# A change to a kernel

A Trainium2 kernel in Tile for eight cores. Each change is traced through the code before it is run; then its result is given, and at the end why.

## The inputs

From the reference program:

~~~python
kernel_name = 'mk_conv_seq_d2_conv_nchw256_b52492'
def setup_float32(seed: int = 0):
    np.random.seed(seed)
    _w = jnp.asarray
    def _rec_inputs():
        import jax
        import jax.numpy as jnp
        _gk = jax.random.key(0)
        x = -0.0005207 + 1.001 * jax.random.normal(jax.random.fold_in(_gk, 1), (2, 256, 64, 64), jnp.float32)
        return x
    x = _rec_inputs()
    def _L0_conv_setup():
        import jax, jax.numpy as jnp
        import numpy as np
        C = 256
        NUM_HEADS = 4
        REDUCTION = 4
        RED = C // REDUCTION
        HEAD_DIM = RED // NUM_HEADS
        SCALE = HEAD_DIM ** (-0.5)
        LN_EPS = 1e-05
        key = jax.random.key(0)
        ks = jax.random.split(key, 9)
        B, H, W = (2, 64, 64)
        x = jax.random.normal(ks[0], (B, C, H, W), dtype=jnp.float32)
        norm_w = jnp.ones((C,), jnp.float32)
        norm_b = jnp.zeros((C,), jnp.float32)
        qkv_w = jax.random.normal(ks[1], (3 * RED, C), jnp.float32) * C ** (-0.5)
        out_w = jax.random.normal(ks[2], (C, RED), jnp.float32) * RED ** (-0.5)
        conv1_w = jax.random.normal(ks[3], (C // 2, C), jnp.float32) * C ** (-0.5)
        conv1_b = jax.random.normal(ks[4], (C // 2,), jnp.float32) * 0.01
        conv2_w = jax.random.normal(ks[5], (1, C // 2), jnp.float32) * (C // 2) ** (-0.5)
        conv2_b = jax.random.normal(ks[6], (1,), jnp.float32) * 0.01
        gamma = jnp.ones((1,), jnp.float32) * 0.5
        return {'x': x, 'norm_w': norm_w, 'norm_b': norm_b, 'qkv_w': qkv_w, 'out_w': out_w, 'conv1_w': conv1_w, 'conv1_b': conv1_b, 'conv2_w': conv2_w, 'conv2_b': conv2_b, 'gamma': gamma}
    _L0_conv_all = _L0_conv_setup()
    _L0_conv_in = {k: v for k, v in _L0_conv_all.items() if k in ('norm_w', 'norm_b', 'qkv_w', 'out_w', 'conv1_w', 'conv1_b', 'conv2_w', 'conv2_b', 'gamma', )}
    del _L0_conv_all
    def _L1_conv_setup():
        import jax, jax.numpy as jnp
        import numpy as np
        HEADS = 4
        key = jax.random.key(0)
        ks = jax.random.split(key, 5)
        return {'x': jax.random.normal(ks[0], (2, 256, 64, 64), dtype=jnp.float32), 'w_qkv': jax.random.normal(ks[1], (768, 256), dtype=jnp.float32) * 0.02, 'b_qkv': jax.random.normal(ks[2], (768,), dtype=jnp.float32) * 0.02, 'w_out': jax.random.normal(ks[3], (256, 256), dtype=jnp.float32) * 0.02, 'b_out': jax.random.normal(ks[4], (256,), dtype=jnp.float32) * 0.02}
    _L1_conv_all = _L1_conv_setup()
    _L1_conv_in = {k: v for k, v in _L1_conv_all.items() if k in ('w_qkv', 'b_qkv', 'w_out', 'b_out', )}
    del _L1_conv_all
    return {
        "x": x,
        "L0_conv_norm_w": _L0_conv_in["norm_w"],
        "L0_conv_norm_b": _L0_conv_in["norm_b"],
        "L0_conv_qkv_w": _L0_conv_in["qkv_w"],
        "L0_conv_out_w": _L0_conv_in["out_w"],
        "L0_conv_conv1_w": _L0_conv_in["conv1_w"],
        "L0_conv_conv1_b": _L0_conv_in["conv1_b"],
        "L0_conv_conv2_w": _L0_conv_in["conv2_w"],
        "L0_conv_conv2_b": _L0_conv_in["conv2_b"],
        "L0_conv_gamma": _L0_conv_in["gamma"],
        "L1_conv_w_qkv": _L1_conv_in["w_qkv"],
        "L1_conv_b_qkv": _L1_conv_in["b_qkv"],
        "L1_conv_w_out": _L1_conv_in["w_out"],
        "L1_conv_b_out": _L1_conv_in["b_out"],
    }
def setup_inputs():
    return {k: jnp.asarray(v).astype(jnp.bfloat16) for k, v in setup_float32(0).items()}
~~~

## The kernel

This version passes the check below.

~~~python
from concourse import bass, mybir
from concourse.dve_ops import TENSOR_TENSOR_REDUCE
from concourse.masks import make_identity
from concourse.kernels.custom_comms.mesh import tile_mesh_allgather_device
BF = mybir.dt.bfloat16
F32 = mybir.dt.float32
ACT = mybir.ActivationFunctionType
ALU = mybir.AluOpType
AX = mybir.AxisListType
GROUPS = [list(range(8))]
class InOrder:
    def __init__(self, tc, engine):
        self._tc, self._engine = tc, engine
    def __getattr__(self, name):
        f = getattr(self._engine, name)
        def call(*a, **k):
            return self._tc.keep_in_program_order(f(*a, **k))
        return call
def input_shard_spec():
    return {}
def kernel(tc, ins, outs):
    nc = tc.nc
    x = ins["x"][:, :, :, :]
    out = outs[0][:, :, :, :]
    xr = x.rearrange("b (j p) h w -> b p j (h w)", p=128)
    outr = out.rearrange("b (j p) h w -> b p j (h w)", p=128)
    with (
        tc.sbuf_pool(name="const", bufs=1) as cp,
        tc.sbuf_pool(name="work", bufs=2) as wp,
        tc.psum_pool(name="ps", bufs=2) as pp,
    ):
        pe, dve, act = InOrder(tc, nc.tensor), InOrder(tc, nc.vector), InOrder(tc, nc.scalar)
        pid = nc.sync.partition_id()
        nc.scalar.preload_act_table_set("exp_and_others")
        def misc(shape, dt, name):
            return pp.tile(shape, dt, name=name, tag="misc", bufs=2)
        xall = cp.tile([128, 8, 2, 512], BF, name="xall")
        xown = cp.tile([128, 2, 512], BF, name="xown")
        def xch(b, j):
            return xall[:, j, :, :] if b == 0 else xown[:]
        def load_chunk(b, j):
            off = ((pid + j) % 8) * 512 if j else pid * 512
            nc.sync.dma_start(out=xch(b, j), in_=xr[b, :, :, bass.ds(off, 512)])
        wq0 = cp.tile([96, 2, 256], BF, name="wq0")
        nc.scalar.dma_start(out=wq0[:], in_=ins["L0_conv_qkv_w"].rearrange("(t p) c -> p t c", p=96))
        nwb = cp.tile([96, 256], BF, name="nwb")
        nc.scalar.dma_start(out=nwb[:], in_=ins["L0_conv_norm_w"][:].partition_broadcast(96))
        nbb = cp.tile([96, 256], BF, name="nbb")
        nc.scalar.dma_start(out=nbb[:], in_=ins["L0_conv_norm_b"][:].partition_broadcast(96))
        for j in range(8):
            load_chunk(0, j)
        load_chunk(1, 0)
        ident = cp.tile([128, 128], BF, name="ident")
        make_identity(nc, ident[:])
        mhalf = cp.tile([128, 4], F32, name="mhalf")
        nc.gpsimd.memset(mhalf[:], -0.5)
        zero = cp.tile([128, 512], BF, name="zero")
        dve.memset(zero[:], 0.0)
        pw = pp.tile([128, 2, 512], F32, name="s", tag="s", bufs=2)
        for i in range(9):
            pe.matmul(pw[:, i % 2, :], zero[:, 0:128], zero[:], start=True, stop=True)
        gam = cp.tile([128, 1], BF, name="gam")
        ow0 = cp.tile([128, 2, 64], BF, name="ow0")
        c1 = cp.tile([128, 256], BF, name="c1")
        b1 = cp.tile([128, 1], BF, name="b1")
        w2 = cp.tile([128, 1], BF, name="w2")
        b2 = cp.tile([128, 1], BF, name="b2")
        wqk = cp.tile([128, 3, 2, 256], BF, name="wqk")
        bq1 = cp.tile([128, 3, 2], BF, name="bq1")
        wo = cp.tile([128, 2, 4, 2, 64], BF, name="wo")
        bo = cp.tile([128, 2], BF, name="bo")
        def late_loads():
            ld = nc.sync.dma_start
            ld(out=gam[:], in_=ins["L0_conv_gamma"][:].partition_broadcast(128))
            ld(out=ow0[:], in_=ins["L0_conv_out_w"].rearrange("(t p) r -> p t r", p=128))
            ld(out=c1[:], in_=ins["L0_conv_conv1_w"][:, :])
            ld(out=b1[:], in_=ins["L0_conv_conv1_b"][:].unsqueeze(1))
            ld(out=w2[:], in_=ins["L0_conv_conv2_w"].rearrange("a o -> o a"))
            ld(out=b2[:], in_=ins["L0_conv_conv2_b"][:].partition_broadcast(128))
            wsrc = ins["L1_conv_w_qkv"].rearrange("(q e s d) c -> e d s q c", q=2, e=2, s=3)
            bsrc = ins["L1_conv_b_qkv"].rearrange("(q e s d) -> e d s q", q=2, e=2, s=3)
            for e in range(2):
                for s in range(3):
                    ld(out=wqk[64 * e:64 * e + 64, s], in_=wsrc[e, :, s])
                    ld(out=bq1[64 * e:64 * e + 64, s, :], in_=bsrc[e, :, s, :])
            for dup in range(2):
                for t in range(2):
                    ld(out=wo[:, t, :, dup, :], in_=ins["L1_conv_w_out"][128 * t:128 * t + 128, :].rearrange("p (h r) -> p h r", h=4))
            ld(out=bo[:], in_=ins["L1_conv_b_out"].rearrange("(t p) -> p t", p=128))
        w1 = cp.tile([96, 2, 256], F32, name="w1")
        wm = cp.tile([96, 2], F32, name="wm")
        wc = cp.tile([96, 2, 256], BF, name="wc")
        wT = cp.tile([128, 2, 193], BF, name="wT")
        dve.memset(wT[:, :, 128:129], 1.0 / 256)
        kT0 = cp.tile([128, 8, 512], BF, name="kT0")
        v00 = cp.tile([128, 32, 4, 17], BF, name="v00")
        pay0 = cp.tile([128, 784], BF, name="kv1")
        gat0 = cp.tile([128, 8, 784], BF, name="kv1g")
        qT = [cp.tile([128, 2, 512], BF, name=f"qT{b}") for b in range(2)]
        stg = [cp.tile([128, 4, 4, 32], BF, name=f"stg{i}") for i in range(2)]
        padm = cp.tile([96, 4, 32], BF, name="padm")
        hm = cp.tile([128, 2], F32, name="hm")
        def kdst(b, j):
            return kT0[:, j, :] if b == 0 else pay0[:, 0:512]
        def vdst(b, j):
            return v00[:, 4 * j:4 * j + 4, :, :] if b == 0 else pay0[:, 512:784].rearrange("p (k h d) -> p k h d", k=4, h=4)
        def k_l0(b, mt):
            i, k = divmod(mt, 4)
            return kT0[:, i, 128 * k:128 * k + 128] if b == 0 else gat0[:, i, 128 * k:128 * k + 128]
        def v_l0(b, mt, h):
            i, k = divmod(mt, 4)
            return v00[:, mt, h, :] if b == 0 else gat0[:, i, 512 + 68 * k + 17 * h:512 + 68 * k + 17 * h + 17]
        for i in range(2):
            dve.memset(stg[i][:], 0.0)
        dve.memset(padm[:], 0.0)
        dve.memset(v00[:, :, :, 16:17], 0.25)
        dve.memset(vdst(1, 0)[:, :, :, 16:17], 0.25)
        dve.tensor_reduce(hm[:], ident[:].rearrange("p (a e d) -> p e a d", a=2, e=2), axis=AX.XY, op=ALU.add)
        for t in range(2):
            dve.custom_op(TENSOR_TENSOR_REDUCE, out=w1[:, t, :], in0=wq0[:, t, :], in1=nwb[:], s0=0.0, s1=1.0, accum_out=wm[:, t:t + 1])
        dve.tensor_scalar_mul(wm[:], wm[:], 1.0 / 256)
        for t in range(2):
            dve.tensor_scalar(wc[:, t, :], w1[:, t, :], wm[:, t:t + 1], None, op0=ALU.subtract)
        xsq00 = wp.tile([128, 2, 512], BF, name="xsq", bufs=1)
        act.activation(xsq00[:], xch(0, 0), ACT.Square)
        pt = misc([128, 2, 192], BF, "pt")
        for ct in range(2):
            for t in range(2):
                pe.transpose(pt[:, ct, 96 * t:96 * t + 96], wc[:, t, 128 * ct:128 * ct + 128], ident[:96, :96])
        dve.tensor_copy(wT[:, :, 0:128], pt[:, :, 64:192])
        act.copy(wT[:, :, 129:193], pt[:, :, 0:64])
        bcol = cp.tile([96, 2], F32, name="bcol")
        bcolb = cp.tile([96, 2], BF, name="bcolb")
        bqc = cp.tile([128, 2], F32, name="bqc")
        brow = cp.tile([128, 64], F32, name="brow")
        def bias_q():
            for t in range(2):
                dve.custom_op(TENSOR_TENSOR_REDUCE, out=w1[:, t, :], in0=wq0[:, t, :], in1=nbb[:], s0=0.0, s1=1.0, accum_out=bcol[:, t:t + 1])
            dve.tensor_copy(bcolb[:], bcol[:])
            dve.tensor_copy(padm[0:64, :, 0:16], ident[0:64, 0:64].rearrange("p (h d) -> p h d", h=4))
            pb = pp.tile([128, 1], F32, name="pbq", tag="acc", bufs=2)
            pe.matmul(pb[:], padm[:].rearrange("p h e -> p (h e)"), bcolb[:, 0:1], start=True, stop=True)
            dve.tensor_scalar(bqc[:], hm[:], pb[:, 0:1], None, op0=ALU.mult)
            dve.tensor_scalar_mul(hm[:], hm[:], 4.0)
        def bias_v():
            bb = cp.tile([96, 128], BF, name="bb")
            dve.tensor_copy(bb[:], bcol[:, 1:2].to_broadcast([96, 128]))
            pb = misc([128, 96], F32, "pb")
            pe.matmul(pb[:], bb[:], ident[:96, :96], start=True, stop=True)
            dve.tensor_copy(brow[:], pb[:, 32:96])
        def chunk_gen(b, j, xsq=None):
            first = xsq is not None
            xc = xch(b, j)
            if not first:
                xsq = wp.tile([128, 2, 512], BF, name="xsq", bufs=1)
                dve.tensor_mul(xsq[:], xc, xc)
            if j == 0:
                pq = pp.tile([128, 4, 64], F32, name="pq0", tag="acc" if first else "misc", bufs=2)
                for blk in range(4):
                    for ct in range(2):
                        pe.matmul(pq[:, blk, :], xc[:, ct, 128 * blk:128 * blk + 128], wT[:, ct, 129:193], start=(ct == 0), stop=(ct == 1))
                if not first:
                    sq = wp.tile([128, 4, 64], F32, name="sq", bufs=1)
                    dve.tensor_copy(sq[:], pq[:])
                    pq = sq
            yield
            pkv = misc([128, 4, 128], F32, "pkv")
            for blk in range(4):
                for ct in range(2):
                    pe.matmul(pkv[:, blk, :], xc[:, ct, 128 * blk:128 * blk + 128], wT[:, ct, 0:128], start=(ct == 0), stop=(ct == 1))
                if blk == 1:
                    yield
            yield
            pst = misc([128, 4, 2], F32, "pst")
            for i, src in enumerate((xc, xsq)):
                for blk in range(4):
                    for ct in range(2):
                        pe.matmul(pst[:, blk, i:i + 1], src[:, ct, 128 * blk:128 * blk + 128], wT[:, ct, 128:129], start=(ct == 0), stop=(ct == 1))
            sx = wp.tile([128, 4], F32, name="sx")
            dve.tensor_copy(sx[:], pst[:, :, 0])
            msq = wp.tile([128, 4], F32, name="msq")
            dve.scalar_tensor_tensor(msq[:], sx[:], 16.0, sx[:], op0=ALU.mult, op1=ALU.mult)
            var = wp.tile([128, 4], F32, name="var")
            dve.scalar_tensor_tensor(var[:], pst[:, :, 1], 16.0, msq[:], op0=ALU.mult, op1=ALU.subtract)
            dve.tensor_scalar(var[:], var[:], 0.0, 16e-5, op0=ALU.max, op1=ALU.add)
            rst = wp.tile([128, 4], F32, name="rst")
            nc.gpsimd.tensor_tensor(rst[:], var[:], mhalf[:], op=ALU.pow)
            rb = rst[:].unsqueeze(2).unsqueeze(3).to_broadcast([128, 4, 4, 16])
            yield
            def staged(i, src):
                dve.tensor_mul(stg[i][:, :, :, 0:16], src.rearrange("p k (h d) -> p k h d", h=4), rb)
            def turned(i):
                pt = misc([128, 512], BF, "ptk") if i or not first else pp.tile([128, 512], BF, name="ptk", tag="acc", bufs=2)
                for blk in range(4):
                    pe.transpose(pt[:, 128 * blk:128 * blk + 128], stg[i][:, blk, :, :].rearrange("p h d -> p (h d)"), ident[:])
                return pt
            def masked(pt, e):
                dve.tensor_scalar(qT[b][:, e, :], pt[:], hm[:, e:e + 1], bqc[:, e:e + 1], op0=ALU.mult, op1=ALU.add)
            if first:
                bias_q()
            if j == 0:
                staged(0, pq[:])
                ptq = turned(0)
            staged(1, pkv[:, :, 0:64])
            if first:
                masked(ptq, 0)
            else:
                dve.tensor_mul(vdst(b, j)[:, :, :, 0:16], pkv[:, :, 64:128].rearrange("p k (h d) -> p k h d", h=4), rb)
            yield
            ptk = turned(1)
            dve.tensor_copy(kdst(b, j), ptk[:])
            if first:
                masked(ptq, 1)
                dve.tensor_mul(vdst(b, j)[:, :, :, 0:16], pkv[:, :, 64:128].rearrange("p k (h d) -> p k h d", h=4), rb)
            elif j == 0:
                yield
                masked(ptq, 0)
                masked(ptq, 1)
        def share0():
            with tc.collective(replica_groups=GROUPS, shared_outs=[gat0[:]], sems=1) as cc:
                (recv,) = cc.sems
                n = cc.remote_dma_broadcast_einops(gat0[:], pay0[:], remote_sem=recv, repeat="R p f -> S p R f")
                cc.wait_inc(recv, n, acquire=[gat0[:]])
        o0 = {}
        acc0 = {}
        def s_l0(b, mt, hp):
            s = pp.tile([128, 2, 512], F32, name="s", tag="s", bufs=2)
            for e in range(2):
                r = slice(64 * e, 64 * e + 64)
                pe.matmul(s[:, e, :], k_l0(b, mt)[r, :], qT[b][r, hp, :], start=True, stop=True)
            return s
        def exp_(s, scale):
            p = wp.tile([128, 2, 512], BF, name="p", tag="p", bufs=4)
            act.activation(p[:], s[:], ACT.Exp, scale=scale)
            return p
        def av_l0(b, mt, hp, p):
            if mt == 0 and hp == 0:
                acc0[b] = pp.tile([128, 4, 4, 17], F32, name="acc0", tag="acc", bufs=2)
            acc = acc0[b]
            for e in range(2):
                h = 2 * e + hp
                for blk in range(4):
                    pe.matmul(acc[:, blk, h, :], p[:, e, 128 * blk:128 * blk + 128], v_l0(b, mt, h),
                                     start=(mt == 0 and hp == 0 and e == 0 and blk == 0), stop=(mt == 31), skip_group_check=True)
            if mt == 31 and hp == 1:
                rs = wp.tile([128, 4, 4], F32, name="rs0")
                dve.reciprocal(rs[:], acc[:, :, :, 16])
                on = wp.tile([128, 4, 4, 16], F32, name="on0")
                dve.tensor_mul(on[:], acc[:, :, :, 0:16], rs[:].unsqueeze(3).to_broadcast([128, 4, 4, 16]))
                o0[b] = on
        owT = cp.tile([64, 2, 128], BF, name="owT")
        c1T = cp.tile([128, 2, 128], BF, name="c1T")
        wqT = cp.tile([128, 3, 2, 2, 128], BF, name="wqT")
        woT = cp.tile([128, 4, 2, 128], BF, name="woT")
        bvrow = cp.tile([128, 256], F32, name="bvrow")
        def weights_gen():
            dve.tensor_scalar_mul(ow0[:], ow0[:], gam[:, 0:1])
            yield
            jobs = []
            pt = misc([64, 2, 128], BF, "pto")
            for t in range(2):
                pe.transpose(pt[:, t, :], ow0[:, t, :], ident[:])
            dve.tensor_copy(owT[:], pt[:])
            yield
            wf = wqT[:].rearrange("p s q t o -> p (s q t) o")
            wof = woT[:].rearrange("p h t c -> p (h t) c")
            jobs.append((c1T[:], [c1[:, 128 * t:128 * t + 128] for t in range(2)]))
            for sq in range(6):
                jobs.append((wf[:, 2 * sq:2 * sq + 2, :], [wqk[:, sq // 2, sq % 2, 128 * t:128 * t + 128] for t in range(2)]))
            for h in range(4):
                jobs.append((wof[:, 2 * h:2 * h + 2, :], [wo[:, t, h, :, :].rearrange("p e r -> p (e r)") for t in range(2)]))
            for dst, srcs in jobs:
                pt = misc([128, 2, 128], BF, "ptw")
                for k, src in enumerate(srcs):
                    pe.transpose(pt[:, k, :], src, ident[:])
                dve.tensor_copy(dst, pt[:])
                yield
            bvb = cp.tile([128, 2, 128], BF, name="bvb")
            dve.tensor_copy(bvb[:], bq1[:, 2, :].unsqueeze(2).to_broadcast([128, 2, 128]))
            yield
            pbv = misc([128, 256], F32, "pbv")
            for q in range(2):
                pe.matmul(pbv[:, 128 * q:128 * q + 128], bvb[:, q, :], ident[:], start=True, stop=True)
            dve.tensor_copy(bvrow[:], pbv[:])
            yield
            bias_v()
        dyn = {}
        def dyn_gen(b):
            pd = misc([128, 512], F32, "pd")
            for ct in range(2):
                pe.matmul(pd[:], c1T[:, ct, :], xch(b, 0)[:, ct, :], start=(ct == 0), stop=(ct == 1))
            d1 = wp.tile([128, 512], BF, name="d1", bufs=1)
            dve.tensor_scalar(d1[:], pd[:], b1[:, 0:1], 0.0, op0=ALU.add, op1=ALU.max)
            yield
            pdy = misc([128, 4], F32, "pdy")
            for blk in range(4):
                pe.matmul(pdy[:, blk:blk + 1], d1[:, 128 * blk:128 * blk + 128], w2[:], start=True, stop=True)
            dy = wp.tile([128, 4], F32, name="dy")
            dve.tensor_scalar(dy[:], pdy[:], b2[:, 0:1], None, op0=ALU.add)
            dyn[b] = dy
        x1 = [cp.tile([128, 2, 512], BF, name=f"x1{b}") for b in range(2)]
        q1 = [cp.tile([128, 2, 512], BF, name=f"q1{b}") for b in range(2)]
        pay = [cp.tile([128, 2064], BF, name=f"pay{b}") for b in range(2)]
        qs = [cp.tile([128, 8, 2, 8, 8], BF, name=f"qs{b}") for b in range(2)]
        qr = [cp.tile([128, 8, 2, 8, 8], BF, name=f"qr{b}") for b in range(2)]
        gat = [cp.tile([128, 8, 2064], BF, name=f"gat{b}") for b in range(2)]
        def l1_init(b):
            nc.gpsimd.memset(pay[b][:, 1024:2064].rearrange("p (k h d) -> p k h d", k=4, h=4)[:, :, :, 64:65], 1.0)
        def l0_out(b):
            ob = wp.tile([128, 4, 64], BF, name="ob")
            on = o0[b][:].rearrange("p k h d -> p k (h d)")
            dve.tensor_add(on, on, brow[:].unsqueeze(1).to_broadcast([128, 4, 64]))
            dve.tensor_mul(ob[:], on, dyn[b][:].unsqueeze(2).to_broadcast([128, 4, 64]))
            yield
            pt = misc([64, 512], BF, "pto0")
            for blk in range(4):
                pe.transpose(pt[:, 128 * blk:128 * blk + 128], ob[:, blk, :], ident[:])
            oT = wp.tile([64, 512], BF, name="oT0")
            dve.tensor_copy(oT[:], pt[:])
            yield
            for t in range(2):
                px = misc([128, 512], F32, "px")
                pe.matmul(px[:], owT[:, t, :], oT[:], start=True, stop=False)
                pe.matmul(px[:], ident[:], xch(b, 0)[:, t, :], start=False, stop=True)
                th = wp.tile([128, 512], F32, name="th", bufs=1)
                act.activation(th[:], px[:], ACT.Tanh, scale=0.5)
                dve.tensor_scalar(x1[b][:, t, :], th[:], 0.5, 0.5, op0=ALU.mult, op1=ALU.add)
                yield
        def l1_proj(b):
            for q in range(2):
                pk = misc([128, 512], F32, "pk")
                for ct in range(2):
                    pe.matmul(pk[:], wqT[:, 1, q, ct, :], x1[b][:, ct, :], start=(ct == 0), stop=(ct == 1))
                dve.tensor_copy(pay[b][:, 512 * q:512 * q + 512], pk[:])
                yield
            wv = wqT[:, 2]
            pv4 = pay[b][:, 1024:2064].rearrange("p (k h d) -> p k h d", k=4, h=4)
            for k2 in range(2):
                pv = misc([128, 2, 256], F32, "pv")
                for kk in range(2):
                    blk = 2 * k2 + kk
                    for ct in range(2):
                        pe.matmul(pv[:, kk, :].rearrange("p (q o) -> p q o", q=2), x1[b][:, ct, 128 * blk:128 * blk + 128],
                                         wv[:, :, ct, :], start=(ct == 0), stop=(ct == 1))
                dve.tensor_add(pv4[:, 2 * k2:2 * k2 + 2, :, 0:64], pv[:].rearrange("p k (h d) -> p k h d", h=4),
                                     bvrow[:].rearrange("p (h d) -> p h d", h=4).unsqueeze(1).to_broadcast([128, 2, 4, 64]))
                yield
            for q in range(2):
                pq = misc([128, 512], F32, "pq")
                for ct in range(2):
                    pe.matmul(pq[:], wqT[:, 0, q, ct, :], x1[b][:, ct, :], start=(ct == 0), stop=(ct == 1))
                dve.tensor_scalar(qs[b][:, :, q, :, :].rearrange("p S i o -> p o S i"),
                                        pq[:].rearrange("p (o S i) -> p o S i", o=8, S=8), bq1[:, 0, q:q + 1], None, op0=ALU.add)
                yield
            with tc.collective(replica_groups=GROUPS, shared_outs=[gat[b][:], qr[b][:]], sems=1) as cc:
                (recv,) = cc.sems
                i1 = cc.remote_dma_broadcast_einops(gat[b][:], pay[b][:], remote_sem=recv, repeat="R p f -> S p R f")
                i2 = cc.remote_dma_broadcast_einops(qr[b][:].rearrange("p R q i o -> p R (q i o)"), qs[b][:].rearrange("p S q i o -> p S (q i o)"),
                                                    remote_sem=recv, rearrange="R p S f -> S p R f")
                cc.wait_inc(recv, i1 + i2, acquire=[gat[b][:], qr[b][:]])
        def l1_recv(b):
            for q in range(2):
                dve.tensor_copy(q1[b][:, q, :].rearrange("p (i R o) -> p i R o", i=8, R=8),
                                      qr[b][:, :, q, :, :].rearrange("p R i o -> p i R o"))
        y = [cp.tile([128, 2, 512], BF, name=f"y{b}") for b in range(2)]
        yg = {}
        acc1 = {}
        ob1 = {}
        def s_l1(b, q, mt):
            r, blk = divmod(mt, 4)
            s = pp.tile([128, 2, 512], F32, name="s", tag="s", bufs=2)
            for e in range(2):
                w = slice(64 * e, 64 * e + 64)
                pe.matmul(s[:, e, :], gat[b][w, r, 512 * q + 128 * blk:512 * q + 128 * blk + 128],
                                 q1[b][w, q, :], start=True, stop=True)
            return s
        def av_l1(b, q, mt, p):
            r, blk = divmod(mt, 4)
            if mt == 0:
                acc1[b, q] = [pp.tile([128, 4, 65], F32, name="acc1", tag="acc", bufs=2) for e in range(2)]
                if q == 0:
                    ob1[b] = wp.tile([128, 4, 4, 64], BF, name="ob1", bufs=1)
            accs = acc1[b, q]
            for e in range(2):
                vo = 1024 + blk * 260 + (2 * q + e) * 65
                for nb in range(4):
                    pe.matmul(accs[e][:, nb, :], p[:, e, 128 * nb:128 * nb + 128], gat[b][:, r, vo:vo + 65],
                                     start=(mt == 0 and nb == 0), stop=(mt == 31), skip_group_check=True)
            if mt == 31:
                for e in range(2):
                    rs = wp.tile([128, 4], F32, name="rs1")
                    dve.reciprocal(rs[:], accs[e][:, :, 64])
                    dve.tensor_mul(ob1[b][:, 2 * q + e, :, :], accs[e][:, :, 0:64], rs[:].unsqueeze(2).to_broadcast([128, 4, 64]))
        def l1_out(b):
            ob = ob1[b]
            for t in range(2):
                for e in range(2):
                    py = misc([128, 4, 64], F32, "py")
                    for h in range(4):
                        pe.matmul(py[:], woT[64 * e:64 * e + 64, h, t, :], ob[64 * e:64 * e + 64, h, :, :],
                                         start=(h == 0), stop=(h == 3))
                    pos = lambda a: a[:, t, :].rearrange("p (k e d) -> p k e d", k=4, e=2)[:, :, e, :]
                    dve.scalar_tensor_tensor(pos(y[b]), py[:], bo[:, t:t + 1], pos(x1[b]), op0=ALU.add, op1=ALU.add)
            yg[b] = cp.tile([128, 8, 1024], BF, name="yg")
            tile_mesh_allgather_device(tc, yg[b][:], y[b][:].rearrange("p t n -> p (t n)"), "R p f -> S p R f", replica_groups=GROUPS)
            for t in range(2):
                nc.sync.dma_start(out=outr[b, :, t, :].rearrange("p (r n) -> p r n", r=8),
                                  in_=yg[b][:].rearrange("p r (t n) -> p r t n", t=2)[:, :, t, :])
        groups = []
        for b in range(2):
            for mt in range(32):
                for hp in range(2):
                    groups.append((lambda b=b, mt=mt, hp=hp: s_l0(b, mt, hp), lambda p, b=b, mt=mt, hp=hp: av_l0(b, mt, hp, p), 1.0))
        for b in range(2):
            for q in range(2):
                for mt in range(32):
                    groups.append((lambda b=b, q=q, mt=mt: s_l1(b, q, mt), lambda p, b=b, q=q, mt=mt: av_l1(b, q, mt, p), 0.125))
        fill = {}
        def at(g, f):
            fill.setdefault(g, []).append(f)
        def spread(g, gen, step=1):
            def piece(g):
                def f():
                    if next(gen, at) is not at:
                        fill.setdefault(g + step, []).insert(0, piece(g + step))
                return f
            at(g, piece(g))
        def chain(*gens):
            for gen in gens:
                yield from gen
                yield
        for j in range(1, 8):
            spread(max(0, 8 * j - 9), chunk_gen(0, j))
        at(0, late_loads)
        spread(18, chunk_gen(1, 0))
        at(26, share0)
        spread(27, chain(weights_gen(), dyn_gen(0)), 2)
        spread(84, chain(dyn_gen(1)))
        for b in range(2):
            at(60 + 64 * b, lambda b=b: l1_init(b))
            spread(67 + 64 * b, chain(l0_out(b), l1_proj(b)))
        at(110, lambda: l1_recv(0))
        at(176, lambda: l1_recv(1))
        at(193, lambda: l1_out(0))
        for _ in chunk_gen(0, 0, xsq00):
            pass
        N = len(groups)
        ss = {g: groups[g][0]() for g in range(2)}
        for g in range(N):
            p = exp_(ss.pop(g), groups[g][2])
            if g + 2 < N:
                ss[g + 2] = groups[g + 2][0]()
            groups[g][1](p)
            for f in fill.get(g, []):
                f()
        l1_out(1)
~~~

## The check

Each version is built for the chip and then run in the instruction-level simulator with its race detector on. The run must end, and the outputs must be finite and agree with the reference within bounds. A version can fail by a data race, a semaphore race, a deadlock, NaN or inf, wrong values, a read of memory that it has not written, or a refusal by the build. The simulator fills memory that was never written with NaN and refuses most reads of bytes that still belong to an earlier tile. Tile gives a tile its slot at its first write; tiles of one tag take their slots in the order in which the code first writes them, while other ready work may be reordered; a deadlock over slots is found when the kernel is built.

## Change 1, to the kernel above

~~~diff
--- before.py
+++ after.py
@@ -96,10 +96,11 @@
         v00 = cp.tile([128, 32, 4, 17], BF, name="v00")
         pay0 = cp.tile([128, 784], BF, name="kv1")
         gat0 = cp.tile([128, 8, 784], BF, name="kv1g")
-        qT = [cp.tile([128, 2, 512], BF, name=f"qT{b}") for b in range(2)]
-        stg = [cp.tile([128, 4, 4, 32], BF, name=f"stg{i}") for i in range(2)]
+        qT = [cp.tile([128, 3, 512], BF, name=f"qT{b}") for b in range(2)]
+        stg = [cp.tile([128, 4, 4, 32], BF, name=f"stg{i}") for i in range(3)]
         padm = cp.tile([96, 4, 32], BF, name="padm")
-        hm = cp.tile([128, 2], F32, name="hm")
+        hm4 = cp.tile([128, 4], F32, name="hm4")
+        hm = cp.tile([128, 3], F32, name="hm")
         def kdst(b, j):
             return kT0[:, j, :] if b == 0 else pay0[:, 0:512]
         def vdst(b, j):
@@ -110,18 +111,20 @@
         def v_l0(b, mt, h):
             i, k = divmod(mt, 4)
             return v00[:, mt, h, :] if b == 0 else gat0[:, i, 512 + 68 * k + 17 * h:512 + 68 * k + 17 * h + 17]
-        for i in range(2):
+        for i in range(3):
             dve.memset(stg[i][:], 0.0)
         dve.memset(padm[:], 0.0)
         dve.memset(v00[:, :, :, 16:17], 0.25)
         dve.memset(vdst(1, 0)[:, :, :, 16:17], 0.25)
-        dve.tensor_reduce(hm[:], ident[:].rearrange("p (a e d) -> p e a d", a=2, e=2), axis=AX.XY, op=ALU.add)
+        dve.tensor_reduce(hm4[:], ident[:].rearrange("p (h d) -> p h d", h=4), axis=AX.X, op=ALU.add)
+        dve.tensor_copy(hm[:, 1:3], hm4[:].rearrange("p (a e) -> p e a", a=2)[:, 1, :])
+        dve.tensor_add(hm[:, 0:1], hm4[:, 0:1], hm4[:, 2:3])
         for t in range(2):
             dve.custom_op(TENSOR_TENSOR_REDUCE, out=w1[:, t, :], in0=wq0[:, t, :], in1=nwb[:], s0=0.0, s1=1.0, accum_out=wm[:, t:t + 1])
         dve.tensor_scalar_mul(wm[:], wm[:], 1.0 / 256)
         for t in range(2):
             dve.tensor_scalar(wc[:, t, :], w1[:, t, :], wm[:, t:t + 1], None, op0=ALU.subtract)
-        xsq00 = wp.tile([128, 2, 512], BF, name="xsq", bufs=1)
+        xsq00 = wp.tile([128, 2, 512], BF, name="xsq", bufs=2)
         act.activation(xsq00[:], xch(0, 0), ACT.Square)
         pt = misc([128, 2, 192], BF, "pt")
         for ct in range(2):
@@ -131,7 +134,7 @@
         act.copy(wT[:, :, 129:193], pt[:, :, 0:64])
         bcol = cp.tile([96, 2], F32, name="bcol")
         bcolb = cp.tile([96, 2], BF, name="bcolb")
-        bqc = cp.tile([128, 2], F32, name="bqc")
+        bqc = cp.tile([128, 3], F32, name="bqc")
         brow = cp.tile([128, 64], F32, name="brow")
         def bias_q():
             for t in range(2):
@@ -148,29 +151,15 @@
             pb = misc([128, 96], F32, "pb")
             pe.matmul(pb[:], bb[:], ident[:96, :96], start=True, stop=True)
             dve.tensor_copy(brow[:], pb[:, 32:96])
-        def chunk_gen(b, j, xsq=None):
-            first = xsq is not None
-            xc = xch(b, j)
-            if not first:
-                xsq = wp.tile([128, 2, 512], BF, name="xsq", bufs=1)
-                dve.tensor_mul(xsq[:], xc, xc)
-            if j == 0:
-                pq = pp.tile([128, 4, 64], F32, name="pq0", tag="acc" if first else "misc", bufs=2)
-                for blk in range(4):
-                    for ct in range(2):
-                        pe.matmul(pq[:, blk, :], xc[:, ct, 128 * blk:128 * blk + 128], wT[:, ct, 129:193], start=(ct == 0), stop=(ct == 1))
-                if not first:
-                    sq = wp.tile([128, 4, 64], F32, name="sq", bufs=1)
-                    dve.tensor_copy(sq[:], pq[:])
-                    pq = sq
-            yield
-            pkv = misc([128, 4, 128], F32, "pkv")
-            for blk in range(4):
+        def squares(xc):
+            xsq = wp.tile([128, 2, 512], BF, name="xsq", bufs=2)
+            dve.tensor_mul(xsq[:], xc, xc)
+            return xsq
+        def project(dst, xc, blks, cols):
+            for i, blk in enumerate(blks):
                 for ct in range(2):
-                    pe.matmul(pkv[:, blk, :], xc[:, ct, 128 * blk:128 * blk + 128], wT[:, ct, 0:128], start=(ct == 0), stop=(ct == 1))
-                if blk == 1:
-                    yield
-            yield
+                    pe.matmul(dst[:, i, :], xc[:, ct, 128 * blk:128 * blk + 128], wT[:, ct, cols], start=(ct == 0), stop=(ct == 1))
+        def stats(xc, xsq):
             pst = misc([128, 4, 2], F32, "pst")
             for i, src in enumerate((xc, xsq)):
                 for blk in range(4):
@@ -183,39 +172,77 @@
             var = wp.tile([128, 4], F32, name="var")
             dve.scalar_tensor_tensor(var[:], pst[:, :, 1], 16.0, msq[:], op0=ALU.mult, op1=ALU.subtract)
             dve.tensor_scalar(var[:], var[:], 0.0, 16e-5, op0=ALU.max, op1=ALU.add)
-            rst = wp.tile([128, 4], F32, name="rst")
+            rst = wp.tile([128, 4], F32, name="rst", bufs=3)
             nc.gpsimd.tensor_tensor(rst[:], var[:], mhalf[:], op=ALU.pow)
-            rb = rst[:].unsqueeze(2).unsqueeze(3).to_broadcast([128, 4, 4, 16])
-            yield
-            def staged(i, src):
-                dve.tensor_mul(stg[i][:, :, :, 0:16], src.rearrange("p k (h d) -> p k h d", h=4), rb)
-            def turned(i):
-                pt = misc([128, 512], BF, "ptk") if i or not first else pp.tile([128, 512], BF, name="ptk", tag="acc", bufs=2)
-                for blk in range(4):
-                    pe.transpose(pt[:, 128 * blk:128 * blk + 128], stg[i][:, blk, :, :].rearrange("p h d -> p (h d)"), ident[:])
-                return pt
-            def masked(pt, e):
-                dve.tensor_scalar(qT[b][:, e, :], pt[:], hm[:, e:e + 1], bqc[:, e:e + 1], op0=ALU.mult, op1=ALU.add)
-            if first:
-                bias_q()
-            if j == 0:
-                staged(0, pq[:])
-                ptq = turned(0)
-            staged(1, pkv[:, :, 0:64])
-            if first:
-                masked(ptq, 0)
-            else:
-                dve.tensor_mul(vdst(b, j)[:, :, :, 0:16], pkv[:, :, 64:128].rearrange("p k (h d) -> p k h d", h=4), rb)
-            yield
+            return rst
+        def scaled(dst, src, rst, lo=0, n=4):
+            dve.tensor_mul(dst, src.rearrange("p k (h d) -> p k h d", h=4),
+                           rst[:, lo:lo + n].unsqueeze(2).unsqueeze(3).to_broadcast([128, n, 4, 16]))
+        def turned(i, tag="misc"):
+            pt = pp.tile([128, 512], BF, name="ptk", tag=tag, bufs=2)
+            for blk in range(4):
+                pe.transpose(pt[:, 128 * blk:128 * blk + 128], stg[i][:, blk, :, :].rearrange("p h d -> p (h d)"), ident[:])
+            return pt
+        def masked(b, pt, e):
+            dve.tensor_scalar(qT[b][:, e, :], pt[:], hm[:, e:e + 1], bqc[:, e:e + 1], op0=ALU.mult, op1=ALU.add)
+        KV = slice(0, 128)
+        QC = slice(129, 193)
+        def first_chunk():
+            xc = xch(0, 0)
+            pq = pp.tile([128, 4, 64], F32, name="pq0", tag="acc", bufs=2)
+            project(pq, xc, range(4), QC)
+            rst = stats(xc, xsq00)
+            pkv = misc([128, 4, 128], F32, "pkv")
+            project(pkv, xc, range(4), KV)
+            bias_q()
+            scaled(stg[0][:, :, :, 0:16], pq[:], rst)
+            ptq = turned(0, "acc")
+            scaled(stg[1][:, :, :, 0:16], pkv[:, :, 0:64], rst)
+            masked(0, ptq, 0)
             ptk = turned(1)
-            dve.tensor_copy(kdst(b, j), ptk[:])
-            if first:
-                masked(ptq, 1)
-                dve.tensor_mul(vdst(b, j)[:, :, :, 0:16], pkv[:, :, 64:128].rearrange("p k (h d) -> p k h d", h=4), rb)
-            elif j == 0:
-                yield
-                masked(ptq, 0)
-                masked(ptq, 1)
+            dve.tensor_copy(kdst(0, 0), ptk[:])
+            masked(0, ptq, 1)
+            masked(0, ptq, 2)
+            scaled(vdst(0, 0)[:, :, :, 0:16], pkv[:, :, 64:128], rst)
+        def chunk_gen(j):
+            xc = xch(0, j)
+            xsq = squares(xc)
+            pkv = misc([128, 4, 128], F32, "pkv")
+            project(pkv[:, 0:2, :], xc, (0, 1), KV)
+            yield
+            project(pkv[:, 2:4, :], xc, (2, 3), KV)
+            yield
+            rst = stats(xc, xsq)
+            yield
+            scaled(stg[1][:, :, :, 0:16], pkv[:, :, 0:64], rst)
+            scaled(vdst(0, j)[:, :, :, 0:16], pkv[:, :, 64:128], rst)
+            yield
+            ptk = turned(1)
+            dve.tensor_copy(kdst(0, j), ptk[:])
+        def own1_gen():
+            xc = xch(1, 0)
+            xsq = squares(xc)
+            yield
+            rst = stats(xc, xsq)
+            yield
+            pq = misc([128, 4, 64], F32, "pq0")
+            project(pq, xc, range(4), QC)
+            scaled(stg[0][:, :, :, 0:16], pq[:], rst)
+            yield
+            for half in range(2):
+                pkv = misc([128, 2, 128], F32, "pkv")
+                project(pkv, xc, (2 * half, 2 * half + 1), KV)
+                scaled(stg[2][:, 2 * half:2 * half + 2, :, 0:16], pkv[:, :, 0:64], rst, 2 * half, 2)
+                scaled(vdst(1, 0)[:, 2 * half:2 * half + 2, :, 0:16], pkv[:, :, 64:128], rst, 2 * half, 2)
+                yield
+            ptk = turned(2)
+            dve.tensor_copy(kdst(1, 0), ptk[:])
+            yield
+            share0()
+            yield
+            ptq = turned(0)
+            for e in range(3):
+                masked(1, ptq, e)
         def share0():
             with tc.collective(replica_groups=GROUPS, shared_outs=[gat0[:]], sems=1) as cc:
                 (recv,) = cc.sems
@@ -226,8 +253,8 @@
         def s_l0(b, mt, hp):
             s = pp.tile([128, 2, 512], F32, name="s", tag="s", bufs=2)
             for e in range(2):
-                r = slice(64 * e, 64 * e + 64)
-                pe.matmul(s[:, e, :], k_l0(b, mt)[r, :], qT[b][r, hp, :], start=True, stop=True)
+                r = slice(0, 128) if hp else slice(64 * e, 64 * e + 64)
+                pe.matmul(s[:, e, :], k_l0(b, mt)[r, :], qT[b][r, 1 + e if hp else 0, :], start=True, stop=True)
             return s
         def exp_(s, scale):
             p = wp.tile([128, 2, 512], BF, name="p", tag="p", bufs=4)
@@ -418,32 +445,32 @@
         fill = {}
         def at(g, f):
             fill.setdefault(g, []).append(f)
-        def spread(g, gen, step=1):
-            def piece(g):
+        def spread(g, gen, steps=(1,)):
+            def piece(g, i):
                 def f():
                     if next(gen, at) is not at:
-                        fill.setdefault(g + step, []).insert(0, piece(g + step))
+                        n = g + steps[min(i, len(steps) - 1)]
+                        fill.setdefault(n, []).append(piece(n, i + 1))
                 return f
-            at(g, piece(g))
+            at(g, piece(g, 0))
         def chain(*gens):
             for gen in gens:
                 yield from gen
                 yield
-        for j in range(1, 8):
-            spread(max(0, 8 * j - 9), chunk_gen(0, j))
         at(0, late_loads)
-        spread(18, chunk_gen(1, 0))
-        at(26, share0)
-        spread(27, chain(weights_gen(), dyn_gen(0)), 2)
+        spread(0, chunk_gen(1))
+        for j in range(2, 8):
+            spread(8 * j - 10, chunk_gen(j), (2, 2, 2, 1))
+        spread(3, own1_gen(), (1, 8, 8, 8, 1, 1, 6))
+        spread(31, chain(weights_gen(), dyn_gen(0)), (2,))
         spread(84, chain(dyn_gen(1)))
         for b in range(2):
             at(60 + 64 * b, lambda b=b: l1_init(b))
-            spread(67 + 64 * b, chain(l0_out(b), l1_proj(b)))
+            spread(71 + 64 * b, chain(l0_out(b), l1_proj(b)))
         at(110, lambda: l1_recv(0))
         at(176, lambda: l1_recv(1))
         at(193, lambda: l1_out(0))
-        for _ in chunk_gen(0, 0, xsq00):
-            pass
+        first_chunk()
         N = len(groups)
         ss = {g: groups[g][0]() for g in range(2)}
         for g in range(N):
~~~

### Trace

1. The diff in order.
- `qT` grows to `[128, 3, 512]`, a third `stg` is added, `hm4` `[128, 4]` is new, and `hm` gets 3 columns.
- Three `stg` memsets. `hm4` comes from `ident`, then `hm` from `hm4`.
- Tag `xsq` goes to `bufs=2`; `bqc` becomes `[128, 3]`.
- `chunk_gen` splits into `squares`, `project`, `stats` (`rst` `bufs=3`), `scaled`, `turned`, `masked`, `first_chunk`, `chunk_gen(j)` and `own1_gen`, which now calls `share0`. Tags: misc and acc.
- `s_l0`: for `hp=1` the contraction takes 128 rows with `qT` column `1 + e`.
- `spread` takes a tuple of steps and appends. Start points move: weights 31, `l0_out` 71 and 135.

2. Masks. `ident[:].rearrange("p (h d) -> p h d", h=4)` summed over X gives `hm4[p,h]=1` for partitions 32h to 32h+31. `rearrange("p (a e) -> p e a", a=2)[:, 1, :]` picks h=1 and h=3, shape [128,2], which matches `hm[:, 1:3]`. `hm[:, 0:1]` is h0+h2. All three columns are written before `bias_q`, whose `tensor_scalar(bqc[:], hm[:], pb[:, 0:1], ...)` matches at [128,3]. The multiplication of `hm` by 4.0 comes after that and before any `masked`, so both batches see the same scale.

3. Heads. `av_l0` uses `h = 2 * e + hp`. For hp=0, e=1: rows 64..127 against column 0, where only head 2 is unmasked in that half; h=2. For hp=1, e=0: all rows against column 1, only head 1; e=1: column 2, head 3. Do pad rows pollute the 128-row sum? `stg` columns 16..31 are memset to 0.0 for all three buffers, and `padm` is zero there, so K rows and q rows of the pads are zero. Masked rows hold 0*finite+0. The scores are right. Each `s[:, e, :]` is 512 fp32, one bank, as before.

4. `first_chunk`. misc order: `pt`, `pst`, `pkv`, `ptk`. `pkv` needs `pt` released by the two copies into `wT`; `ptk` needs `pst` released by the `var` line, issued earlier. acc order: `pq0`, `pbq`, `ptk`; the third needs `pq0` released by `scaled(stg[0]...)`, which precedes `turned(0, "acc")`. That multiply needs `rst`, from `var`, from `pst`, all earlier. `acc0` then takes the slot of `pbq`. No cycle.

5. `spread` by hand. chunk 1 runs at g=0,1,2,3,4. chunk 2 starts at 6 with steps 2,2,2,1: 6,8,10,12,13. chunk 7: 46,48,50,52,53. Scores of group g+2 are written at iteration g before the fill. Chunk 1 is first read by group 8 at iteration 6 (ready at 4); chunk 2 by group 16 at 14 (ready at 13); chunk 7 by group 56 at 54 (ready at 53). Every trace-time read follows its write.

6. `own1_gen` runs at 3, 4, 12, 20, 28, 29, 30, 36. At 20 and 28 the halves project blocks 0,1 and 2,3, write `stg[2]` and `vdst(1, 0)` for those blocks with `rst[:, lo:lo + n]`, lo 0 then 2. At 29 `kdst(1, 0)` fills all 512 K columns; at 30 `share0` sends `pay0`, whose 0.25 columns were memset early. All 784 columns are written. `qT[1]` is filled at 36; the first batch-1 score is at iteration 62. `stg[0]` is written at 12 and transposed at 36: `chunk_gen` touches only `stg[1]`, so nothing overwrites it.

7. Can misc lock, with `pkv` held over several groups? At 12, `fill[12]` has own1's piece (appended at 4) ahead of chunk 2's (appended at 10). Own `pq0` needs a slot while chunk 2's `pkv` is still live, since its `scaled` comes later on the in-order vector queue. Chunk 2's `pst` was released at 10, so the other slot is free. At 20 and 28 the same order holds: chunk 3 or 4 `pkv` plus one own `pkv`, two live. At 36: chunk 5's `pkv` plus `ptq`, and `masked` follows at once. At 33 and 35 weights take the one free slot and copy it out immediately.
Would strict rotation of slots be a problem? The earlier code placed chunk(1,0)'s `pq` third after chunk 3's `pkv` and `pst`, with its `tensor_copy(sq[:], pq[:])` ahead of chunk 3's last `pkv` reader; strict rotation would already have locked there, so a freed slot is what is taken. Never three live.

8. `rst`, three slots: own1's value lives from 4 to 28. Others by then: chunk 2 at 10, chunk 3 at 18, chunk 4 at 26; each earlier one is finished by its `scaled` (12, 20). Even if chunk 4's write had to await own1's release, own1's last read at 28 is ahead of chunk 4's `scaled` in that list. `xsq`, two slots: own1's (3) is read at 4; chunk 2's (6) at 10. Closed.

9. PSUM groups: `project(pkv[:, 2:4, :], xc, (2, 3), KV)` indexes 0,1 of the slice, blocks 2,3. The Trainium skill's PSUM page says a first matmul clears bits over the bank, not data; every (start, stop) pair closes before the next start in that bank, so finished blocks keep their sums.

10. Later order. Weights at 31 step 2: `pto` 33, jobs 35..55, `bvb` 57, `pbv` 59, `bias_v` 61, `dyn_gen(0)` 63 and 65. `l0_out(0)` at 71 finds `o0[0]` (63), `brow` and `dyn[0]` (65). The collective falls at 82, `l1_recv(0)` at 110. Batch 1: `o0[1]` 127, `l0_out` 135, collective 146, `l1_recv(1)` 176, first use 190. In order.

11. Space, per partition in bytes with 32-byte padding. Constants up to `padm`: 67,904, including `xall` 16,384, `gat0` 12,544, `qT` 6,144, `stg` 3,072. `hm4` to `bb`: 76,256. `x1`, `q1`, `pay`, `qs`, `qr`: 100,896. `gat` 66,048: 166,944. `y`, `yg`: 187,424. Work: `xsq` 4,096, `p` 8,192, `on0` 2,048, `oT0` 2,048, `th` 2,048, `ob1` 2,048, `d1` and `ob` 1,024 each, small tiles 544: total 210,496. The SBUF page gives about 208 KiB usable: it fits by about 2,300. Scratch inside the imported helpers is not printed.

12. Operands: `hm` work is SBUF fp32 on the vector engine; `scaled` has one PSUM input; the `pow` stays on GpSimd with SBUF only. All legal.

13. Weighing. No fault was met. The riskiest new access is own `pq0` or `pkv` taking a misc slot at 12, 20 and 28 while a chunk's `pkv` is live; the earlier `pst` release in `stats` closes it. Space is tight but sums under the limit. The forecast is a pass.

Verdict before the run: it passes the check (chance of passing: 86 in 100).

### Result

The version passed the check.

## Why change 1 passed

A near version deadlocked:

~~~text
concourse.bass_interp.DeadlockException: Deadlock detected!
Tile xsq_468 (needed by I-469, InstTensorTensor from kernel.py::17) is waiting for a slot of tag 'xsq' (without tag= or offset=, a tile's tag is its name) of pool 'work' (bufs=1); all of that tag's slots are held by xsq_448.
Tile pst_524 (needed by I-525, InstMatmult from kernel.py::17) is waiting for a slot of tag 'misc' of pool 'ps' (bufs=2); all of that tag's slots are held by pkv_450, pq0_470.
If the tiles on a line above must be live at the same time, raise bufs= for their tag or give some of them another tag.
[cut]
~~~

From that version to this one (the hunks that bear on the fault; 2 others are left out):

~~~diff
--- before.py
+++ after.py
@@ -125,5 +125,5 @@
         for t in range(2):
             dve.tensor_scalar(wc[:, t, :], w1[:, t, :], wm[:, t:t + 1], None, op0=ALU.subtract)
-        xsq00 = wp.tile([128, 2, 512], BF, name="xsq", bufs=1)
+        xsq00 = wp.tile([128, 2, 512], BF, name="xsq", bufs=2)
         act.activation(xsq00[:], xch(0, 0), ACT.Square)
         pt = misc([128, 2, 192], BF, "pt")
@@ -152,27 +152,13 @@
             pe.matmul(pb[:], bb[:], ident[:96, :96], start=True, stop=True)
             dve.tensor_copy(brow[:], pb[:, 32:96])
-        def chunk_gen(b, j, xsq=None):
-            first = xsq is not None
-            xc = xch(b, j)
-            if not first:
-                xsq = wp.tile([128, 2, 512], BF, name="xsq", bufs=1)
-                dve.tensor_mul(xsq[:], xc, xc)
-            if j == 0:
-                pq = pp.tile([128, 4, 64], F32, name="pq0", tag="acc" if first else "misc", bufs=2)
-                for blk in range(4):
-                    for ct in range(2):
-                        pe.matmul(pq[:, blk, :], xc[:, ct, 128 * blk:128 * blk + 128], wT[:, ct, 129:193], start=(ct == 0), stop=(ct == 1))
-                if not first:
-                    sq = wp.tile([128, 4, 64], F32, name="sq", bufs=1)
-                    dve.tensor_copy(sq[:], pq[:])
-                    pq = sq
-                    yield
-            pkv = misc([128, 4, 128], F32, "pkv")
-            for blk in range(4):
+        def squares(xc):
+            xsq = wp.tile([128, 2, 512], BF, name="xsq", bufs=2)
+            dve.tensor_mul(xsq[:], xc, xc)
+            return xsq
+        def project(dst, xc, blks, cols):
+            for i, blk in enumerate(blks):
                 for ct in range(2):
-                    pe.matmul(pkv[:, blk, :], xc[:, ct, 128 * blk:128 * blk + 128], wT[:, ct, 0:128], start=(ct == 0), stop=(ct == 1))
-                if blk == 1:
-                    yield
-            yield
+                    pe.matmul(dst[:, i, :], xc[:, ct, 128 * blk:128 * blk + 128], wT[:, ct, cols], start=(ct == 0), stop=(ct == 1))
+        def stats(xc, xsq):
             pst = misc([128, 4, 2], F32, "pst")
             for i, src in enumerate((xc, xsq)):
@@ -187,38 +173,75 @@
             dve.scalar_tensor_tensor(var[:], pst[:, :, 1], 16.0, msq[:], op0=ALU.mult, op1=ALU.subtract)
             dve.tensor_scalar(var[:], var[:], 0.0, 16e-5, op0=ALU.max, op1=ALU.add)
-            rst = wp.tile([128, 4], F32, name="rst")
+            rst = wp.tile([128, 4], F32, name="rst", bufs=3)
             nc.gpsimd.tensor_tensor(rst[:], var[:], mhalf[:], op=ALU.pow)
-            rb = rst[:].unsqueeze(2).unsqueeze(3).to_broadcast([128, 4, 4, 16])
-            yield
-            def staged(i, src):
-                dve.tensor_mul(stg[i][:, :, :, 0:16], src.rearrange("p k (h d) -> p k h d", h=4), rb)
-            def turned(i):
-                pt = misc([128, 512], BF, "ptk") if i or not first else pp.tile([128, 512], BF, name="ptk", tag="acc", bufs=2)
-                for blk in range(4):
-                    pe.transpose(pt[:, 128 * blk:128 * blk + 128], stg[i][:, blk, :, :].rearrange("p h d -> p (h d)"), ident[:])
-                return pt
-            def masked(pt, e):
-                dve.tensor_scalar(qT[b][:, e, :], pt[:], hm[:, e:e + 1], bqc[:, e:e + 1], op0=ALU.mult, op1=ALU.add)
-            if first:
-                bias_q()
-            if j == 0:
-                staged(0, pq[:])
-                ptq = turned(0)
-            staged(1, pkv[:, :, 0:64])
-            if first:
-                masked(ptq, 0)
-            else:
-                dve.tensor_mul(vdst(b, j)[:, :, :, 0:16], pkv[:, :, 64:128].rearrange("p k (h d) -> p k h d", h=4), rb)
-            yield
+            return rst
+        def scaled(dst, src, rst, lo=0, n=4):
+            dve.tensor_mul(dst, src.rearrange("p k (h d) -> p k h d", h=4),
+                           rst[:, lo:lo + n].unsqueeze(2).unsqueeze(3).to_broadcast([128, n, 4, 16]))
+        def turned(i, tag="misc"):
+            pt = pp.tile([128, 512], BF, name="ptk", tag=tag, bufs=2)
+            for blk in range(4):
+                pe.transpose(pt[:, 128 * blk:128 * blk + 128], stg[i][:, blk, :, :].rearrange("p h d -> p (h d)"), ident[:])
+            return pt
+        def masked(b, pt, e):
+            dve.tensor_scalar(qT[b][:, e, :], pt[:], hm[:, e:e + 1], bqc[:, e:e + 1], op0=ALU.mult, op1=ALU.add)
+        KV = slice(0, 128)
+        QC = slice(129, 193)
+        def first_chunk():
+            xc = xch(0, 0)
+            pq = pp.tile([128, 4, 64], F32, name="pq0", tag="acc", bufs=2)
+            project(pq, xc, range(4), QC)
+            rst = stats(xc, xsq00)
+            pkv = misc([128, 4, 128], F32, "pkv")
+            project(pkv, xc, range(4), KV)
+            bias_q()
+            scaled(stg[0][:, :, :, 0:16], pq[:], rst)
+            ptq = turned(0, "acc")
+            scaled(stg[1][:, :, :, 0:16], pkv[:, :, 0:64], rst)
+            masked(0, ptq, 0)
             ptk = turned(1)
-            dve.tensor_copy(kdst(b, j), ptk[:])
-            if first:
-                masked(ptq, 1)
-                masked(ptq, 2)
-                dve.tensor_mul(vdst(b, j)[:, :, :, 0:16], pkv[:, :, 64:128].rearrange("p k (h d) -> p k h d", h=4), rb)
-            elif j == 0:
-                yield
-                for e in range(3):
-                    masked(ptq, e)
+            dve.tensor_copy(kdst(0, 0), ptk[:])
+            masked(0, ptq, 1)
+            masked(0, ptq, 2)
+            scaled(vdst(0, 0)[:, :, :, 0:16], pkv[:, :, 64:128], rst)
+        def chunk_gen(j):
+            xc = xch(0, j)
+            xsq = squares(xc)
+            pkv = misc([128, 4, 128], F32, "pkv")
+            project(pkv[:, 0:2, :], xc, (0, 1), KV)
+            yield
+            project(pkv[:, 2:4, :], xc, (2, 3), KV)
+            yield
+            rst = stats(xc, xsq)
+            yield
+            scaled(stg[1][:, :, :, 0:16], pkv[:, :, 0:64], rst)
+            scaled(vdst(0, j)[:, :, :, 0:16], pkv[:, :, 64:128], rst)
+            yield
+            ptk = turned(1)
+            dve.tensor_copy(kdst(0, j), ptk[:])
+        def own1_gen():
+            xc = xch(1, 0)
+            xsq = squares(xc)
+            yield
+            rst = stats(xc, xsq)
+            yield
+            pq = misc([128, 4, 64], F32, "pq0")
+            project(pq, xc, range(4), QC)
+            scaled(stg[0][:, :, :, 0:16], pq[:], rst)
+            yield
+            for half in range(2):
+                pkv = misc([128, 2, 128], F32, "pkv")
+                project(pkv, xc, (2 * half, 2 * half + 1), KV)
+                scaled(stg[2][:, 2 * half:2 * half + 2, :, 0:16], pkv[:, :, 0:64], rst, 2 * half, 2)
+                scaled(vdst(1, 0)[:, 2 * half:2 * half + 2, :, 0:16], pkv[:, :, 64:128], rst, 2 * half, 2)
+                yield
+            ptk = turned(2)
+            dve.tensor_copy(kdst(1, 0), ptk[:])
+            yield
+            share0()
+            yield
+            ptq = turned(0)
+            for e in range(3):
+                masked(1, ptq, e)
         def share0():
             with tc.collective(replica_groups=GROUPS, shared_outs=[gat0[:]], sems=1) as cc:
@@ -436,19 +459,17 @@
                 yield
         at(0, late_loads)
-        spread(0, chunk_gen(0, 1))
+        spread(0, chunk_gen(1))
         for j in range(2, 8):
-            spread(8 * j - 10, chunk_gen(0, j), (2, 2, 2, 1))
-        spread(7, chunk_gen(1, 0), (4, 4, 4, 4, 4))
-        at(31, share0)
-        spread(27, chain(weights_gen(), dyn_gen(0)), (2,))
+            spread(8 * j - 10, chunk_gen(j), (2, 2, 2, 1))
+        spread(3, own1_gen(), (1, 8, 8, 8, 1, 1, 6))
+        spread(31, chain(weights_gen(), dyn_gen(0)), (2,))
         spread(84, chain(dyn_gen(1)))
         for b in range(2):
             at(60 + 64 * b, lambda b=b: l1_init(b))
-            spread(67 + 64 * b, chain(l0_out(b), l1_proj(b)))
+            spread(71 + 64 * b, chain(l0_out(b), l1_proj(b)))
         at(110, lambda: l1_recv(0))
         at(176, lambda: l1_recv(1))
         at(193, lambda: l1_out(0))
-        for _ in chunk_gen(0, 0, xsq00):
-            pass
+        first_chunk()
         N = len(groups)
         ss = {g: groups[g][0]() for g in range(2)}
~~~

The easiest place to break is tag `misc` (two slots) while an early `pkv` waits for its `scaled`. In the near version chunk 2 starts at 6 and takes xsq_448 and pkv_450 (the numbers in the message fit: its four matmuls and the 13 tiles and instructions of iteration 7 fill 451 to 467). At 7 `chunk_gen(1, 0)` issues the multiply into xsq_468, then pq0_470.

With `bufs=1`, xsq_468 waits for xsq_448, whose last readers are the matmuls into pst_524. That tile waits for a `misc` slot, both held by pkv_450 and pq0_470. pq0_470 is released by `dve.tensor_copy(sq[:], pq[:])`, held in program order behind the blocked multiply. The ring closes at build.

Here `own1_gen` runs `squares` at 3 and `stats` at 4, before chunk 2's squares at 6, and `xsq` has `bufs=2`. `pq0` comes only at 12, after chunk 2's `stats` at 10, and `scaled(stg[0][:, :, :, 0:16], pq[:], rst)` follows at once with `rst` from 4. In `fill[12]` that piece precedes chunk 2's `scaled`, so only `pkv` and `pq0` are live. At 20, 28 and 36 the count is again two.

The rule comes from the message and code: the release that a tile waits for must not depend on work held in program order behind the instruction that is to write that tile.

On a chip. No chip run of this version is shown, and a pass in the simulator leaves that open.

The trace in hindsight. The forecast was right. Step 7 decided it: "Never three live" recounts correctly at 12, 20, 28 and 36. Step 8's `xsq` and `rst` lifetimes also recount, as do the 210,496 bytes of step 11.

Step 4 is false in "the third needs `pq0` released by": `bias_q()` runs earlier, and its `dve.tensor_scalar(bqc[:], hm[:], pb[:, 0:1], None, op0=ALU.mult)` frees `pbq` before `scaled(stg[0]...)` frees `pq0`, so either slot serves, and the step's next sentence, that `acc0` takes the slot of `pbq`, is not settled by the code. The absence of a cycle stands.

Step 11 left the imported helpers' scratch open and step 7 inferred slot choice from the earlier code; the pass settles that the build fits and finds no slot cycle.

To carry over. When generators sharing a two-slot PSUM tag are re-spaced, list the live tiles at each meeting point in fill order, and check that each holder's releasing read is not queued on its in-order engine behind an instruction that waits for another slot whose release in turn depends on that read.
